# A change to a kernel

A Trainium2 kernel in raw Bass. Each change is traced through the code before it is run; then its result is given, and at the end why.

## The inputs

From the reference program:

~~~python
kernel_name = 'mk_macaron_d1_jaxref_r8_f4b648'
~~~

The reference program's inputs, by name, type and shape:

~~~text
L0_attn_x: float32 [4, 1024, 128]
L0_attn_wq: float32 [128, 128]
L0_attn_wk: float32 [128, 128]
L0_attn_wv: float32 [128, 256]
L0_attn_wg: float32 [128, 256]
L0_attn_wo: float32 [256, 128]
L0_ffn_w_freq_real: float32 [128, 128]
L0_ffn_w_freq_imag: float32 [128, 128]
L0_ffn_bias: float32 [128]
~~~

## The kernel

This version passes the check below. Lines that stand in the diff are not repeated here, as marked.

~~~python
import numpy as np
import concourse.bass as bass
from concourse import mybir
from contextlib import ExitStack
BATCHES, SEQ, D = 4, 1024, 128
HEADS, KEY, VAL = 8, 16, 32
PAIRS = HEADS // 2
CHUNK = 128
CHUNKS = SEQ // CHUNK
TILES = BATCHES * CHUNKS
QK = 2 * HEADS * KEY
VW = HEADS * VAL
VA = VAL + 1
# ... lines 14 to 20 stand in the diff
CONST_W = 770 + HEADS * VA
W_RE, W_IM, W_QKVG, W_O, W_BIAS = (
    slice(0, 128), slice(128, 256), slice(256, 256 + QK + 2 * VW),
    slice(1024, 1280), slice(1280, 1408))
WEIGHT_W = 1408
def macaron_kernel(nc: bass.Bass, xin: bass.AP, weights: bass.AP, consts: bass.AP,
                   rope: bass.AP, floor: bass.AP, out: bass.AP):
    fp32 = mybir.dt.float32
    ALU = mybir.AluOpType
    ACT = mybir.ActivationFunctionType
    AX = mybir.AxisListType
    ctx = ExitStack()
    with ctx:
        def sb(name, shape):
            return ctx.enter_context(nc.sbuf_tensor(name, shape, fp32))
        def bank(name):
            return ctx.enter_context(nc.psum_tensor(name, [128, 512], fp32))
        def sem(name):
            return ctx.enter_context(nc.semaphore(name))
        cst = sb("cst", [128, CONST_W])
        wts = sb("wts", [128, WEIGHT_W])
        rope_t = sb("rope_t", [128, CHUNKS, 2, QK])
        floor_t = sb("floor_t", [128, CHUNKS, HEADS])
        ident = cst[:, IDENT]
        a_t = sb("a_t", [128, 128])
        b_t = sb("b_t", [128, 128])
        m_raw = sb("m_raw", [128, 128])
        m_c = sb("m_c", [128, 128])
        w_c = sb("w_c", [128, QK + 2 * VW])
        half_bias = sb("half_bias", [128, 128])
        neg_half = sb("neg_half", [128, HEADS])
        x_in_t = sb("x_in_t", [128, STEP, 2 * D])
        xb = sb("xb", [128, 2, D])
        x1 = sb("x1", [128, STEP, D])
        x2 = sb("x2", [128, 2, D])
        xb2 = sb("xb2", [128, 2, D])
        x1t = sb("x1t", [128, CHUNK])
        x2t = sb("x2t", [128, CHUNK])
        bn = [sb(f"bn{n}", [128, 6]) for n in range(3)]
        mv = [sb(f"mv{n}", [128, 2]) for n in range(3)]
        ve = [sb(f"ve{n}", [128, 2, 1]) for n in range(3)]
        rs = [sb(f"rs{n}", [128, 2, 1]) for n in range(3)]
        term = sb("term", [128, 2, 2, QK])
        qk = sb("qk", [128, 2, QK])
        v_aug = sb("v_aug", [128, 2, HEADS, VA])
        sg = sb("sg", [128, 2, HEADS, VAL])
        k_t = sb("k_t", [128, CHUNK])
        q_pad = sb("q_pad", [128, 2, CHUNK])
        probs = [sb(f"probs{n}", [128, PAIRS, CHUNK]) for n in range(2)]
        state = sb("state", [128, BATCHES, HEADS * VA])
        d_state = sb("d_state", [128, HEADS * VA])
        osq = sb("osq", [128, HEADS, VAL])
        ssq = sb("ssq", [128, HEADS])
        ms = sb("ms", [128, HEADS])
# ... lines 75 to 81 stand in the diff
        ps_qk = bank("ps_qk")
        ps_vg = bank("ps_vg")
        ps_s0 = bank("ps_s0")
        ps_s1 = bank("ps_s1")
        ps_o = bank("ps_o")
        ps_t2 = bank("ps_t2")
        ps_t1 = bank("ps_t1")
        ps_f = bank("ps_f")
        ps_s = [ps_s0, ps_s1]
        o_v = ps_o[:, 0:HEADS * VA].rearrange("p (h d) -> p h d", h=HEADS)
        s_wts, s_cst, s_floor = sem("wts_in"), sem("cst_in"), sem("floor_in")
        s_rope = sem("rope_in")
        s_x = [sem(f"x_in{n}") for n in range(STEP)]
        s_setup_pe, s_setup_act, s_setup_pool = sem("setup_pe"), sem("setup_act"), sem("setup_pool")
        s_setup_dve = sem("setup_dve")
# ... lines 97 to 108 stand in the diff
        s_pair = [sem(f"pair_scored{n}") for n in range(2)]
        s_p = [sem(f"probs_ready{n}") for n in range(2)]
        s_bn = [sem(f"bn_stats{n}") for n in range(3)]
        s_mv = [sem(f"mean_var{n}") for n in range(3)]
        s_ve = [sem(f"var_eps{n}") for n in range(3)]
        s_rs = [sem(f"rstd_norm{n}") for n in range(3)]
# ... lines 115 to 129 stand in the diff
        @block.sync
        def _(sp):
            sp.dma_start(wts[:], weights).then_inc(s_wts, 16)
# ... lines 133 to 170 stand in the diff
        def _(pool):
            nc.gpsimd.memset(neg_half[:], -0.5)
            nc.gpsimd.memset(state[:], 0.0)
            nc.gpsimd.memset(v_aug[:, :, :, VAL:VA], 1.0).then_inc(s_setup_pool, 1)
            pool.wait_ge(s_wts, 16)
            nc.gpsimd.tensor_scalar(half_bias[:], wts[:, W_BIAS], 0.5, None,
                                    ALU.mult).then_inc(s_setup_pool, 1)
            pool.wait_ge(s_setup_pool, 2)
            def root(n, t, par):
                pool.wait_ge(s_ve[n], t + 1)
# ... lines 181 to 220 stand in the diff
        @block.scalar
        def _(act):
            act.wait_ge(s_setup_pe, 1)
            nc.scalar.copy(a_t[:], ps_qk[:, 0:128])
            nc.scalar.copy(b_t[:], ps_qk[:, 128:256]).then_inc(s_setup_act, 1)
            act.wait_ge(s_setup_pe, 2)
            nc.scalar.mul(m_raw[:], ps_qk[:, 256:384], 0.5 / D).then_inc(s_setup_act, 1)
            act.wait_ge(s_setup_pe, 3)
            nc.scalar.copy(w_c[:, 0:512], ps_vg[:])
            nc.scalar.copy(w_c[:, 512:768], ps_f[:, 0:256]).then_inc(s_setup_act, 1)
            act.wait_ge(s_setup_pe, 4)
# ... lines 232 to 267 stand in the diff
                                         scale=RMS_EPS ** 0.5).then_inc(s_osq, 1)
            run(act, slot)
        @block.vector
        def _(dve):
            nc.vector.memset(ps_s0[:], 0.0)
            nc.vector.memset(ps_s1[:], 0.0).then_inc(s_setup_dve, 1)
            def norm(n, src, t, par):
                nc.vector.bn_stats(bn[n][:], src).then_inc(s_bn[n], 1)
                dve.wait_ge(s_bn[n], t + 1)
                dve.sem_inc(s_dve_held, 1)
                nc.vector.bn_aggr(mv[n][:], bn[n][:]).then_inc(s_mv[n], 1)
                dve.wait_ge(s_mv[n], t + 1)
                nc.vector.tensor_scalar(ve[n][:, par, :], mv[n][:, 1:2], LN_EPS, None,
                                        ALU.add).then_inc(s_ve[n], 1)
            def masked(n, c):
                dve.wait_ge(s_sc[n], c + 1)
                nc.vector.tensor_tensor(
                    probs[n][:], ps_s[n][:].rearrange("p (h i) -> p h i", h=PAIRS),
# ... lines 286 to 317 stand in the diff
                    src = ps_qk[:, 0:QK]
                    swapped = src.rearrange("p (m two) -> p m two", two=2)[:, :, ::-1]
                    nc.vector.scalar_tensor_tensor(term[:, par, 0, :], src, rs[1][:, par, :],
                                                   rope_t[:, bass.ds(ch, 1), 0, :],
                                                   ALU.mult, ALU.mult)
                    nc.vector.scalar_tensor_tensor(
                        term[:, par, 1, :].rearrange("p (m two) -> p m two", two=2), swapped,
# ... lines 325 to 361 stand in the diff
        @block.tensor
        def _(pe):
            mm = nc.tensor.matmul
            pe.wait_ge(s_wts, 16)
            pe.wait_ge(s_cst, 16)
            w_re, w_im = wts[:, W_RE], wts[:, W_IM]
            cos_m, sin_m, neg_sin = cst[:, COS_M], cst[:, SIN_M], cst[:, NEG_SIN_M]
            mm(ps_qk[:, 0:128], w_re, cos_m, start=True, stop=False)
            mm(ps_qk[:, 0:128], w_im, sin_m, start=False, stop=True)
            mm(ps_qk[:, 128:256], w_im, cos_m, start=True, stop=False)
            mm(ps_qk[:, 128:256], w_re, neg_sin, start=False, stop=True).then_inc(s_setup_pe, 1)
            pe.wait_ge(s_setup_act, 1)
            mm(ps_qk[:, 256:384], a_t[:], cos_m, start=True, stop=False)
            mm(ps_qk[:, 256:384], b_t[:], neg_sin, start=False, stop=True).then_inc(s_setup_pe, 1)
            mm(ps_vg[:], cst[:, CENTRE], wts[:, W_QKVG.start:W_QKVG.start + 512], start=True, stop=True)
            mm(ps_f[:, 0:256], cst[:, CENTRE], wts[:, W_QKVG.start + 512:W_QKVG.stop],
               start=True, stop=True).then_inc(s_setup_pe, 1)
            pe.wait_ge(s_setup_act, 2)
            mm(ps_qk[:, 384:512], cst[:, CENTRE], m_raw[:], start=True, stop=True).then_inc(s_setup_pe, 1)
            pe.wait_ge(s_setup_act, 4)
            pe.wait_ge(s_setup_dve, 1)
            pe.wait_ge(s_setup_pool, 2)
            def scores(pair):
                ps = ps_s[pair % 2][:].rearrange("p (h i) -> p h i", h=PAIRS)
                rows, at = slice(32 * pair, 32 * pair + 32), 2 * (pair // 2)
                for j in range(0, CHUNK, 32):
                    last = mm(ps[j:j + 32, at:at + 2, j:CHUNK], k_t[rows, j:j + 32],
                              q_pad[rows, :, j:CHUNK], start=True, stop=True)
                return last
            def weigh(n, par):
                for h in range(PAIRS):
                    pair, parity = n + 2 * (h // 2), h % 2
                    at = parity * PAIRS + pair
                    for i in range(0, CHUNK, 64):
                        last = mm(ps_o[i:i + 64, at * VA:(at + 1) * VA], probs[n][:, h, i:i + 64],
                                  v_aug[:, par, at, :], start=False, stop=(n == 1),
# ... lines 398 to 480 stand in the diff
    n = np.arange(D)
    ang = 2.0 * np.pi * ((n[:, None] * n[None, :]) % D) / D
    heads = np.arange(HEADS)
    order = np.concatenate([heads[0::2], heads[1::2]])
    cst = np.zeros((128, CONST_W), f)
    cst[:, COS_M], cst[:, SIN_M], cst[:, NEG_SIN_M] = np.cos(ang), np.sin(ang), -np.sin(ang)
    cst[:, CENTRE] = np.eye(D) - 1.0 / D
    cst[:, IDENT] = np.eye(128)
    cst[:, CAUSAL] = n[:, None] <= n[None, :]
    cst[:, BLOCK] = (n[:, None] // KEY == order[None, :]).repeat(VA, 1)
    cst[:, PARITY] = (n[:, None] // KEY) % 2 == np.arange(2)[None, :]
    lin = np.linspace(0.0, 1.0, KEY // 2).astype(f)
    angle = np.repeat(f(1.0) / np.power(f(10000.0), lin), 2).astype(f)
    pos = np.arange(SEQ, dtype=f)
    turn = (pos[:, None] * angle[None, :]).astype(f).astype(np.float64)
    cos, sin = np.cos(turn), np.sin(turn) * np.where(np.arange(KEY) % 2, 1.0, -1.0)
    decay = np.log1p(-np.power(2.0, -5.0 - heads)).astype(f).astype(np.float64)
    grow = np.exp(pos.astype(np.float64)[:, None] * decay[None, :])
    rope = np.empty((SEQ, 2, 2, HEADS, KEY), np.float64)
    for n_, tab in enumerate((cos, sin)):
        rope[:, n_, 0] = tab[:, None, :] * grow[:, :, None]
        rope[:, n_, 1] = tab[:, None, :] / grow[:, :, None] * KEY ** -0.5
    rope = rope.reshape(CHUNKS, CHUNK, 2 * QK).astype(f)
    rows = np.cumsum(grow, axis=0)[:, order]
    floor = (rows * RMS_EPS).reshape(CHUNKS, CHUNK, HEADS).transpose(1, 0, 2)
    return cst, rope, np.ascontiguousarray(floor).astype(f)
def kernel(L0_attn_x, L0_attn_wq, L0_attn_wk, L0_attn_wv, L0_attn_wg, L0_attn_wo,
           L0_ffn_w_freq_real, L0_ffn_w_freq_imag, L0_ffn_bias):
    import concourse.bacc as bacc
    from concourse.bass_utils import run_bass_kernel_spmd
    def by_parity(w):
        return w.reshape(-1, PAIRS, 2, VAL).transpose(0, 2, 1, 3).reshape(-1, VW)
    x = np.asarray(L0_attn_x).reshape(BATCHES, CHUNKS, CHUNK, D).transpose(1, 0, 2, 3)
    x = x.reshape(TILES, CHUNK, D)
    xin = np.ascontiguousarray(np.concatenate([x, x.transpose(0, 2, 1)], axis=2))
    wo = by_parity(np.asarray(L0_attn_wo).T).T.reshape(2, 128, D).transpose(1, 0, 2).reshape(128, 2 * D)
    weights = np.ascontiguousarray(np.concatenate([
        np.asarray(L0_ffn_w_freq_real), np.asarray(L0_ffn_w_freq_imag),
        np.asarray(L0_attn_wq), np.asarray(L0_attn_wk),
        by_parity(np.asarray(L0_attn_wv)), by_parity(np.asarray(L0_attn_wg)), wo,
        np.repeat(np.asarray(L0_ffn_bias).reshape(1, D), 128, axis=0)], axis=1))
    cst, rope, floor = constants()
    nc = bacc.Bacc("TRN2", target_bir_lowering=False, num_devices=1)
    arrays = {"xin": xin, "weights": weights, "consts": cst, "rope": rope, "row_floor": floor}
    aps = [nc.dram_tensor(n, v.shape, mybir.dt.float32, kind="ExternalInput").ap()
           for n, v in arrays.items()]
    out = nc.dram_tensor("out", (TILES, CHUNK, D), mybir.dt.float32, kind="ExternalOutput").ap()
    macaron_kernel(nc, *aps, out)
    got = run_bass_kernel_spmd(nc, [arrays], core_ids=[0]).results[0]["out"]
    return got.reshape(CHUNKS, BATCHES, CHUNK, D).transpose(1, 0, 2, 3).reshape(BATCHES, SEQ, D)
~~~

## The check

Each version is built for the chip and then run in the instruction-level simulator with its race detector on. The run must end, and the outputs must be finite and agree with the reference within bounds. A version can fail by a data race, a semaphore race, a deadlock, NaN or inf, wrong values, a read of memory that it has not written, or a refusal by the build. The simulator fills memory that was never written with NaN and refuses most reads of bytes that still belong to an earlier tile.

## Change 1, to the kernel above

~~~diff
--- before.py
+++ after.py
@@ -14,7 +14,7 @@
 LN_EPS = 1e-5
 RMS_EPS = 1e-5
 STEP = BATCHES
-DEPTH = 3
+DEPTH = 5
 COS_M, SIN_M, NEG_SIN_M, CENTRE, IDENT, CAUSAL, BLOCK, PARITY = (
     slice(0, 128), slice(128, 256), slice(256, 384), slice(384, 512), slice(512, 640),
     slice(640, 768), slice(768, 768 + HEADS * VA), slice(768 + HEADS * VA, 770 + HEADS * VA))
@@ -75,7 +75,7 @@
         den = sb("den", [128, HEADS])
         w8 = sb("w8", [128, HEADS])
         rstd = sb("rstd", [128, HEADS, 1])
-        gate = sb("gate", [128, HEADS, VAL])
+        og = sb("og", [128, 2, HEADS, VAL])
         y = sb("y", [128, HEADS * VAL])
         y_t = sb("y_t", [128, 2, CHUNK])
         res = sb("res", [128, 2, D])
@@ -97,12 +97,12 @@
         s_dve_held, s_pe_held = sem("dve_held"), sem("pe_held")
         s_out = [sem(f"out_stored{n}") for n in range(2)]
         (s_f1, s_x1, s_xb, s_x1t_ps, s_x1t, s_qk_ps, s_vg_ps, s_term, s_qk, s_v, s_sg,
-         s_qkt_ps, s_qkt, s_o, s_osq, s_ms, s_den, s_w8, s_rstd, s_gate, s_y, s_yt_ps, s_yt,
+         s_qkt_ps, s_qkt, s_o, s_osq, s_ms, s_den, s_w8, s_rstd, s_og, s_y, s_yt_ps, s_yt,
          s_wo, s_x2, s_xb2, s_x2t_ps, s_x2t, s_st_ps, s_dst, s_st, s_f2, s_res) = [sem(n) for n in (
              "f1_done", "x1_ready", "xb_ready", "x1t_in_psum", "x1t_ready", "qk_in_psum",
              "vg_in_psum", "rope_terms", "qk_ready", "v_ready", "silu_ready", "qkt_in_psum",
              "qkt_ready", "o_done", "o_squares", "o_mean_sq", "den_ready", "w8_ready",
-             "rstd_ready", "gate_ready", "y_ready", "yt_in_psum", "yt_ready", "wo_done",
+             "rstd_ready", "gated", "y_ready", "yt_in_psum", "yt_ready", "wo_done",
              "x2_ready", "xb2_ready", "x2t_in_psum", "x2t_ready", "dstate_in_psum",
              "dstate_masked", "state_ready", "f2_done", "res_ready")]
         s_sc = [sem(f"scores_done{n}") for n in range(2)]
@@ -115,15 +115,18 @@
         def ge(eng, s, value):
             if not isinstance(value, int) or value > 0:
                 eng.wait_ge(s, value)
+        def upto(t):
+            return min(t + 1, TILES) if isinstance(t, int) else t + 1
         def run(eng, slot):
-            for i in range(2):
-                for u in range(STEP):
-                    slot(i, u, lambda lag: i * STEP + u >= lag)
+            for s in range(2 * STEP):
+                slot(s // STEP, s % STEP, lambda lag: 0 <= s - lag < TILES)
             with eng.Fori(2, CHUNKS) as i:
                 for u in range(STEP):
                     slot(i, u, lambda lag: True)
-            for u in range(DEPTH):
-                slot(CHUNKS, u, lambda lag: u < lag)
+            for s in range(TILES, TILES + DEPTH):
+                slot(s // STEP, s % STEP, lambda lag: 0 <= s - lag < TILES)
+        def tiles(i, u):
+            return [i * STEP + u - lag for lag in range(DEPTH + 1)]
         def chunk_of(i, n):
             return i + n // BATCHES
         block = ctx.enter_context(nc.Block())
@@ -133,38 +136,37 @@
             sp.dma_start(cst[:], consts).then_inc(s_cst, 16)
             for n in range(STEP):
                 sp.dma_start(x_in_t[:, n, :], xin[n, :, :]).then_inc(s_x[n], 16)
-            sp.dma_start(rope_t[:, 0, :, :], rope[0, :, :].rearrange("p (s n) -> p s n", s=2)).then_inc(s_rope, 16)
+            sp.dma_start(rope_t[:, 0, :, :],
+                         rope[0, :, :].rearrange("p (s n) -> p s n", s=2)).then_inc(s_rope, 16)
             sp.dma_start(floor_t[:, :, :], floor).then_inc(s_floor, 16)
-            def slot(i, u, loads, stores):
-                if loads and u == 0:
+            def slot(i, u, tables, loads, stores):
+                _, a, _, _, _, e = tiles(i, u)
+                if tables and u == 0:
                     c = chunk_of(i, 0)
                     sp.wait_ge(s_rope, c * 16 + 16)
                     sp.dma_start(rope_t[:, bass.ds(c + 1, 1), :, :],
                                  rope[bass.ds(c + 1, 1), :, :].rearrange("o p (s n) -> p o s n", s=2)
                                  ).then_inc(s_rope, 16)
                 if loads:
-                    t = i * STEP + u
-                    sp.wait_ge(s_bn[0], t + 1)
-                    sp.wait_ge(s_xb, t + 1)
-                    sp.wait_ge(s_f1, t + 1)
-                    sp.dma_start(x_in_t[:, u, :],
-                                 xin[bass.ds(t + STEP, 1), :, :].rearrange("o p n -> (o p) n")
-                                 ).then_inc(s_x[u], 16)
+                    sp.wait_ge(s_bn[0], a + 1)
+                    sp.wait_ge(s_xb, a + 1)
+                    sp.wait_ge(s_f1, a + 1)
+                    at = (u - 1) % STEP
+                    sp.dma_start(x_in_t[:, at, :],
+                                 xin[bass.ds(a + STEP, 1), :, :].rearrange("o p n -> (o p) n")
+                                 ).then_inc(s_x[at], 16)
                 if stores:
-                    d = i * STEP + u - 3
-                    sp.wait_ge(s_res, d + 1)
-                    sp.dma_start(out[bass.ds(d, 1), :, :].rearrange("o p n -> (o p) n"),
-                                 res[:, (u - 3) % 2, :]).then_inc(s_out[(u - 3) % 2], 16)
-            for i in range(2):
-                for u in range(STEP):
-                    slot(i, u, True, i * STEP + u >= DEPTH)
+                    par = (u - 5) % 2
+                    sp.wait_ge(s_res, e + 1)
+                    sp.dma_start(out[bass.ds(e, 1), :, :].rearrange("o p n -> (o p) n"),
+                                 res[:, par, :]).then_inc(s_out[par], 16)
+            for s in range(2 * STEP):
+                slot(s // STEP, s % STEP, True, s >= 1, s >= DEPTH)
             with sp.Fori(2, CHUNKS - 1) as i:
                 for u in range(STEP):
-                    slot(i, u, True, True)
-            for u in range(STEP):
-                slot(CHUNKS - 1, u, False, True)
-            for u in range(DEPTH):
-                slot(CHUNKS, u, False, True)
+                    slot(i, u, True, True, True)
+            for s in range(TILES - STEP, TILES + DEPTH):
+                slot(s // STEP, s % STEP, False, s - 1 + STEP < TILES, True)
             for n in range(2):
                 sp.wait_ge(s_out[n], 16 * (TILES // 2))
         @block.gpsimd
@@ -181,40 +183,44 @@
                 nc.gpsimd.tensor_tensor(rs[n][:, par, :], ve[n][:, par, :], neg_half[:, 0:1],
                                         ALU.pow).then_inc(s_rs[n], 1)
             def slot(i, u, on):
-                a, b, c, d = (i * STEP + u - lag for lag in range(4))
-                if on(3):
+                p, a, b, c, d, e = tiles(i, u)
+                if on(5):
+                    par = (u - 5) % 2
+                    ge(pool, s_res, e - 1)
+                    root(2, e, par)
+                    pool.wait_ge(s_x2, e + 1)
+                    nc.gpsimd.tensor_tensor(xb2[:, par, :], x2[:, par, :], half_bias[:],
+                                            ALU.add).then_inc(s_xb2, 1)
+                if on(4):
                     pool.wait_ge(s_w8, d + 1)
                     nc.gpsimd.tensor_tensor(rstd[:, :, 0], w8[:], neg_half[:],
                                             ALU.pow).then_inc(s_rstd, 1)
                     pool.wait_ge(s_rstd, d + 1)
-                    pool.wait_ge(s_sg, d + 1)
-                    ge(pool, s_y, d)
-                    nc.gpsimd.tensor_tensor(gate[:], sg[:, (u - 3) % 2, :, :],
+                    pool.wait_ge(s_og, d + 1)
+                    ge(pool, s_yt_ps, d)
+                    nc.gpsimd.tensor_tensor(y[:].rearrange("p (h d) -> p h d", h=HEADS),
+                                            og[:, (u - 4) % 2, :, :],
                                             rstd[:].to_broadcast([128, HEADS, VAL]),
-                                            ALU.mult).then_inc(s_gate, 1)
+                                            ALU.mult).then_inc(s_y, 1)
+                if on(2):
+                    par = (u - 2) % 2
+                    pool.wait_ge(s_term, b + 1)
+                    ge(pool, s_st_ps, b - 1)
+                    nc.gpsimd.tensor_tensor(qk[:, par, :], term[:, par, 0, :],
+                                            term[:, par, 1, :], ALU.add).then_inc(s_qk, 1)
                 if on(0):
-                    ge(pool, s_x1, a - 1)
-                    root(0, a, u % 2)
+                    ge(pool, s_x1, p - 1)
+                    root(0, p, u % 2)
                     pool.wait_ge(s_x[u % STEP], chunk_of(i, u) * 16 + 16)
                     nc.gpsimd.tensor_tensor(xb[:, u % 2, :], x_in_t[:, u % STEP, 0:D],
                                             half_bias[:], ALU.add).then_inc(s_xb, 1)
+                if on(1):
                     ge(pool, s_sg, a - 1)
-                    root(1, a, u % 2)
-                if on(1):
-                    pool.wait_ge(s_term, b + 1)
-                    ge(pool, s_st_ps, b - 1)
-                    nc.gpsimd.tensor_tensor(qk[:, (u - 1) % 2, :], term[:, (u - 1) % 2, 0, :],
-                                            term[:, (u - 1) % 2, 1, :], ALU.add).then_inc(s_qk, 1)
-                if on(3):
-                    ge(pool, s_res, d - 1)
-                    root(2, d, (u - 3) % 2)
-                    pool.wait_ge(s_x2, d + 1)
-                    nc.gpsimd.tensor_tensor(xb2[:, (u - 3) % 2, :], x2[:, (u - 3) % 2, :],
-                                            half_bias[:], ALU.add).then_inc(s_xb2, 1)
-                if on(2):
+                    root(1, a, (u - 1) % 2)
+                if on(3):
                     pool.wait_ge(s_dst, c + 1)
                     pool.wait_ge(s_o, c + 1)
-                    bt = (u - 2) % BATCHES
+                    bt = (u - 3) % BATCHES
                     nc.gpsimd.tensor_tensor(state[:, bt, :], state[:, bt, :], d_state[:],
                                             ALU.add).then_inc(s_st, 1)
             run(pool, slot)
@@ -232,36 +238,41 @@
             nc.scalar.copy(m_c[:], ps_qk[:, 384:512]).then_inc(s_setup_act, 1)
             act.wait_ge(s_setup_pool, 2)
             def slot(i, u, on):
-                a, b, c, d = (i * STEP + u - lag for lag in range(4))
-                if on(1):
+                p, a, b, c, d, e = tiles(i, u)
+                if on(2):
                     act.wait_ge(s_x1t_ps, b + 1)
+                if on(5):
+                    act.wait_ge(s_x2t_ps, e + 1)
+                if on(2):
                     nc.scalar.copy(x1t[:], ps_t1[:, 0:CHUNK]).then_inc(s_x1t, 1)
-                    par = (u - 1) % 2
+                if on(5):
+                    nc.scalar.copy(x2t[:], ps_t1[:, CHUNK:2 * CHUNK]).then_inc(s_x2t, 1)
+                if on(2):
+                    par = (u - 2) % 2
                     act.wait_ge(s_vg_ps, b + 1)
                     act.wait_ge(s_rs[1], b + 1)
                     ge(act, s_st_ps, b - 1)
                     nc.scalar.activation(v_aug[:, par, :, 0:VAL],
                                          ps_vg[:, 0:VW].rearrange("p (h d) -> p h d", h=HEADS),
                                          ACT.Copy, scale=rs[1][:, par, :]).then_inc(s_v, 1)
-                    ge(act, s_gate, b - 1)
+                    ge(act, s_og, b - 1)
                     nc.scalar.activation(sg[:, par, :, :],
                                          ps_vg[:, VW:2 * VW].rearrange("p (h d) -> p h d", h=HEADS),
                                          ACT.Silu, scale=rs[1][:, par, :]).then_inc(s_sg, 1)
-                if on(3):
+                if on(2):
+                    act.wait_ge(s_qkt_ps, b + 1)
+                if on(4):
                     act.wait_ge(s_yt_ps, d + 1)
-                    nc.scalar.copy(y_t[:], ps_t2[:, 0:256].rearrange("p (n c) -> p n c", n=2)
-                                   ).then_inc(s_yt, 1)
-                if on(1):
-                    act.wait_ge(s_qkt_ps, b + 1)
+                if on(2):
                     for n in range(2):
                         nc.scalar.activation(q_pad[:, n, :], ps_t2[:, 0:CHUNK], ACT.Copy,
                                              scale=cst[:, PARITY.start + n:PARITY.start + n + 1])
                     nc.scalar.copy(k_t[:], ps_t2[:, CHUNK:2 * CHUNK]).then_inc(s_qkt, 1)
-                if on(3):
-                    act.wait_ge(s_x2t_ps, d + 1)
-                    nc.scalar.copy(x2t[:], ps_t1[:, 0:CHUNK]).then_inc(s_x2t, 1)
-                if on(2):
-                    act.wait_ge(s_o, c + 1)
+                if on(4):
+                    nc.scalar.copy(y_t[:], ps_t2[:, 2 * CHUNK:].rearrange("p (n c) -> p n c", n=2)
+                                   ).then_inc(s_yt, 1)
+                if on(3):
+                    act.wait_ge(s_og, c + 1)
                     ge(act, s_w8, c)
                     nc.scalar.activation(osq[:], o_v[:, :, 0:VAL], ACT.Square)
                     nc.scalar.activation(ssq[:], o_v[:, :, VAL], ACT.Square,
@@ -286,32 +297,41 @@
                     cst[:, CAUSAL].rearrange("p (o i) -> p o i", o=1).to_broadcast([128, PAIRS, CHUNK]),
                     ALU.mult).then_inc(s_p[n], 1)
             def slot(i, u, on):
-                a, b, c, d = (i * STEP + u - lag for lag in range(4))
+                p, a, b, c, d, e = tiles(i, u)
+                if on(4):
+                    dve.wait_ge(s_osq, d + 1)
+                    nc.vector.tensor_reduce(ms[:], osq[:], AX.X, ALU.add).then_inc(s_ms, 1)
+                    nc.vector.tensor_tensor(
+                        den[:], ssq[:],
+                        floor_t[:, bass.ds(chunk_of(i, u - 4), 1), :].rearrange("p o h -> p (o h)"),
+                        ALU.max).then_inc(s_den, 1)
+                    dve.wait_ge(s_ms, d + 1)
+                    dve.wait_ge(s_den, d + 1)
+                    ge(dve, s_rstd, d)
+                    nc.vector.scalar_tensor_tensor(w8[:], ms[:], 1.0 / VAL, den[:],
+                                                   ALU.mult, ALU.add).then_inc(s_w8, 1)
                 if on(0):
                     dve.wait_ge(s_x[u % STEP], chunk_of(i, u) * 16 + 16)
-                    norm(0, x_in_t[:, u % STEP, 0:D], a, u % 2)
-                if on(0):
+                    norm(0, x_in_t[:, u % STEP, 0:D], p, u % 2)
+                if on(1):
+                    par = (u - 1) % 2
                     dve.wait_ge(s_f1, a + 1)
                     dve.wait_ge(s_rs[0], a + 1)
                     dve.wait_ge(s_xb, a + 1)
-                    nc.vector.scalar_tensor_tensor(x1[:, u % STEP, :], ps_f[:, 0:D],
-                                                   rs[0][:, u % 2, :], xb[:, u % 2, :],
+                    nc.vector.scalar_tensor_tensor(x1[:, (u - 1) % STEP, :], ps_f[:, 0:D],
+                                                   rs[0][:, par, :], xb[:, par, :],
                                                    ALU.mult, ALU.add).then_inc(s_x1, 1)
+                if on(3):
+                    masked(0, c)
+                if on(1):
                     dve.wait_ge(s_x1, a + 1)
-                    norm(1, x1[:, u % STEP, :], a, u % 2)
-                if on(2):
-                    masked(0, c)
-                if on(3):
-                    dve.wait_ge(s_gate, d + 1)
-                    nc.vector.tensor_tensor(y[:].rearrange("p (h d) -> p h d", h=HEADS),
-                                            o_v[:, :, 0:VAL], gate[:], ALU.mult).then_inc(s_y, 1)
-                if on(2):
+                    norm(1, x1[:, (u - 1) % STEP, :], a, (u - 1) % 2)
+                if on(3):
                     masked(1, c)
-                if on(1):
-                    par = (u - 1) % 2
-                    if u == 1 and on(0):
-                        dve.wait_ge(s_rope, chunk_of(i, 0) * 16 + 16)
-                    ch = chunk_of(i, u - 1)
+                if on(2):
+                    par, ch = (u - 2) % 2, chunk_of(i, u - 2)
+                    if u == 2:
+                        dve.wait_ge(s_rope, ch * 16 + 16)
                     dve.wait_ge(s_qk_ps, b + 1)
                     dve.wait_ge(s_rs[1], b + 1)
                     ge(dve, s_qk, b - 1)
@@ -325,37 +345,34 @@
                         rs[1][:, par, :],
                         rope_t[:, bass.ds(ch, 1), 1, :].rearrange("p o (m two) -> p (o m) two", two=2),
                         ALU.mult, ALU.mult).then_inc(s_term, 1)
-                if on(3):
-                    dve.wait_ge(s_wo, d + 1)
-                    nc.vector.tensor_tensor(x2[:, (u - 3) % 2, :], ps_f[:, 0:D],
-                                            x1[:, (u - 3) % STEP, :], ALU.add).then_inc(s_x2, 1)
-                    dve.wait_ge(s_x2, d + 1)
-                    norm(2, x2[:, (u - 3) % 2, :], d, (u - 3) % 2)
-                if on(2):
+                if on(5):
+                    par = (u - 5) % 2
+                    dve.wait_ge(s_f2, e + 1)
+                    dve.wait_ge(s_rs[2], e + 1)
+                    dve.wait_ge(s_xb2, e + 1)
+                    ge(dve, s_out[par], 16 * (i * (STEP // 2) + (u - 5) // 2))
+                    nc.vector.scalar_tensor_tensor(res[:, par, :], ps_f[:, 0:D],
+                                                   rs[2][:, par, :], xb2[:, par, :],
+                                                   ALU.mult, ALU.add).then_inc(s_res, 1)
+                if on(3):
+                    dve.wait_ge(s_o, c + 1)
+                    dve.wait_ge(s_sg, c + 1)
+                    ge(dve, s_y, c - 1)
+                    nc.vector.tensor_tensor(og[:, (u - 3) % 2, :, :], o_v[:, :, 0:VAL],
+                                            sg[:, (u - 3) % 2, :, :], ALU.mult).then_inc(s_og, 1)
                     dve.wait_ge(s_st_ps, c + 1)
                     ge(dve, s_st, c)
                     nc.vector.tensor_tensor(d_state[:], ps_s0[:, 0:HEADS * VA],
                                             cst[:, BLOCK], ALU.mult).then_inc(s_dst, 1)
-                if on(3):
-                    dve.wait_ge(s_f2, d + 1)
-                    dve.wait_ge(s_rs[2], d + 1)
-                    dve.wait_ge(s_xb2, d + 1)
-                    ge(dve, s_out[(u - 3) % 2], 16 * (i * (STEP // 2) + (u - 3) // 2))
-                    nc.vector.scalar_tensor_tensor(res[:, (u - 3) % 2, :], ps_f[:, 0:D],
-                                                   rs[2][:, (u - 3) % 2, :], xb2[:, (u - 3) % 2, :],
-                                                   ALU.mult, ALU.add).then_inc(s_res, 1)
-                if on(2):
-                    dve.wait_ge(s_osq, c + 1)
-                    nc.vector.tensor_reduce(ms[:], osq[:], AX.X, ALU.add).then_inc(s_ms, 1)
-                    nc.vector.tensor_tensor(
-                        den[:], ssq[:],
-                        floor_t[:, bass.ds(chunk_of(i, u - 2), 1), :].rearrange("p o h -> p (o h)"),
-                        ALU.max).then_inc(s_den, 1)
-                    dve.wait_ge(s_ms, c + 1)
-                    dve.wait_ge(s_den, c + 1)
-                    ge(dve, s_rstd, c)
-                    nc.vector.scalar_tensor_tensor(w8[:], ms[:], 1.0 / VAL, den[:],
-                                                   ALU.mult, ALU.add).then_inc(s_w8, 1)
+                if on(4):
+                    par = (u - 4) % 2
+                    dve.wait_ge(s_wo, d + 1)
+                    ge(dve, s_x2t_ps, d - 1)
+                    ge(dve, s_xb2, d - 1)
+                    nc.vector.tensor_tensor(x2[:, par, :], ps_f[:, 0:D],
+                                            x1[:, (u - 4) % STEP, :], ALU.add).then_inc(s_x2, 1)
+                    dve.wait_ge(s_x2, d + 1)
+                    norm(2, x2[:, par, :], d, par)
             dve.wait_ge(s_cst, 16)
             dve.wait_ge(s_floor, 16)
             run(dve, slot)
@@ -398,83 +415,82 @@
                                   skip_group_check=True)
                 return last
             def slot(i, u, on):
-                a, b, c, d = (i * STEP + u - lag for lag in range(4))
-                if on(1):
-                    ge(pe, s_x2t, b - 2)
-                    pe.wait_ge(s_x1, b + 1)
-                    nc.tensor.transpose(ps_t1[:, 0:CHUNK], x1[:, (u - 1) % STEP, :],
-                                        ident).then_inc(s_x1t_ps, 1)
-                if on(2):
+                p, a, b, c, d, e = tiles(i, u)
+                if on(3):
+                    pe.wait_ge(s_qkt, c + 1)
                     ge(pe, s_dst, c)
-                    pe.wait_ge(s_qkt, c + 1)
                     ge(pe, s_p[1], c)
                     pe.sem_inc(s_pe_held, 1)
                     scores(0).then_inc(s_pair[0], 1)
                     scores(1).then_inc(s_pair[1], 1)
-                if on(0):
-                    ge(pe, s_res, a - 3)
-                    pe.wait_ge(s_x[u % STEP], chunk_of(i, u) * 16 + 16)
-                    mm(ps_f[:, 0:D], x_in_t[:, u % STEP, D:2 * D], m_c[:],
+                if on(2):
+                    ge(pe, s_x2t, e)
+                    pe.wait_ge(s_x1, b + 1)
+                    nc.tensor.transpose(ps_t1[:, 0:CHUNK], x1[:, (u - 2) % STEP, :],
+                                        ident).then_inc(s_x1t_ps, 1)
+                if on(5):
+                    pe.wait_ge(s_x2, e + 1)
+                    ge(pe, s_x2t, e)
+                    nc.tensor.transpose(ps_t1[:, CHUNK:2 * CHUNK], x2[:, (u - 5) % 2, :],
+                                        ident).then_inc(s_x2t_ps, 1)
+                if on(1):
+                    ge(pe, s_x2, upto(e))
+                    pe.wait_ge(s_x[(u - 1) % STEP], chunk_of(i, u - 1) * 16 + 16)
+                    mm(ps_f[:, 0:D], x_in_t[:, (u - 1) % STEP, D:2 * D], m_c[:],
                        start=True, stop=True).then_inc(s_f1, 1)
-                if on(2):
+                if on(3):
                     for n in range(2):
                         pe.wait_ge(s_pair[n], c + 1)
                         pe.sem_inc(s_pe_held, 1)
                         scores(2 + n).then_inc(s_sc[n], 1)
-                if on(1):
+                if on(2):
                     pe.wait_ge(s_x1t, b + 1)
                     ge(pe, s_term, b)
                     mm(ps_qk[:, 0:QK], x1t[:], w_c[:, 0:QK], start=True, stop=True).then_inc(s_qk_ps, 1)
                     ge(pe, s_sg, b)
                     mm(ps_vg[:], x1t[:], w_c[:, QK:], start=True, stop=True).then_inc(s_vg_ps, 1)
-                if on(3):
-                    pe.wait_ge(s_y, d + 1)
-                    ge(pe, s_qkt, d + 2 if not isinstance(d, int) else min(d + 2, TILES))
-                    nc.tensor.transpose(ps_t2[:, 0:CHUNK], y[:, 0:128], ident)
-                    nc.tensor.transpose(ps_t2[:, CHUNK:2 * CHUNK], y[:, 128:256],
-                                        ident).then_inc(s_yt_ps, 1)
-                if on(2):
-                    ge(pe, s_y, c)
+                if on(5):
+                    pe.wait_ge(s_x2t, e + 1)
+                    ge(pe, s_x1, upto(a))
+                    mm(ps_f[:, 0:D], x2t[:], m_c[:], start=True, stop=True).then_inc(s_f2, 1)
+                if on(3):
+                    ge(pe, s_osq, c)
                     ge(pe, s_st, c - 1)
-                    bt = (u - 2) % BATCHES
+                    bt = (u - 3) % BATCHES
                     half = PAIRS * VA
                     for n in range(2):
                         mm(ps_o[:, n * half:(n + 1) * half], q_pad[:, n, :],
                            state[:, bt, n * half:(n + 1) * half], start=(n == 0), stop=False,
                            skip_group_check=True)
                     pe.wait_ge(s_v, c + 1)
-                    pe.wait_ge(s_p[0], c + 1)
-                    weigh(0, (u - 2) % 2)
-                if on(3):
+                    for n in range(2):
+                        pe.wait_ge(s_p[n], c + 1)
+                        last = weigh(n, (u - 3) % 2)
+                    last.then_inc(s_o, 1)
+                if on(2):
+                    pe.wait_ge(s_qk, b + 1)
+                    ge(pe, s_yt, upto(d - 1))
+                    nc.tensor.transpose(ps_t2[:, 0:CHUNK], qk[:, (u - 2) % 2, 0:128], ident)
+                    nc.tensor.transpose(ps_t2[:, CHUNK:2 * CHUNK], qk[:, (u - 2) % 2, 128:256],
+                                        ident).then_inc(s_qkt_ps, 1)
+                if on(4):
+                    pe.wait_ge(s_y, d + 1)
+                    ge(pe, s_qkt, upto(b - 1))
+                    nc.tensor.transpose(ps_t2[:, 2 * CHUNK:3 * CHUNK], y[:, 0:128], ident)
+                    nc.tensor.transpose(ps_t2[:, 3 * CHUNK:4 * CHUNK], y[:, 128:256],
+                                        ident).then_inc(s_yt_ps, 1)
+                if on(3):
+                    mm(ps_s0[:, 0:HEADS * VA], qk[:, (u - 3) % 2, 128:256], v_aug[:, (u - 3) % 2, :, :],
+                       start=True, stop=True).then_inc(s_st_ps, 1)
+                if on(4):
                     pe.wait_ge(s_yt, d + 1)
-                    if on(0):
-                        pe.wait_ge(s_x1, a + 1)
-                    else:
-                        ge(pe, s_res, d)
+                    ge(pe, s_x1, upto(a))
+                    ge(pe, s_res, upto(e))
                     for n in range(2):
                         last = mm(ps_f[:, 0:D], y_t[:, n, :],
                                   wts[:, W_O.start + n * 128:W_O.start + (n + 1) * 128],
                                   start=(n == 0), stop=(n == 1))
                     last.then_inc(s_wo, 1)
-                if on(2):
-                    pe.wait_ge(s_p[1], c + 1)
-                    weigh(1, (u - 2) % 2).then_inc(s_o, 1)
-                if on(1):
-                    pe.wait_ge(s_qk, b + 1)
-                    ge(pe, s_yt, b - 1)
-                    nc.tensor.transpose(ps_t2[:, 0:CHUNK], qk[:, (u - 1) % 2, 0:128], ident)
-                    nc.tensor.transpose(ps_t2[:, CHUNK:2 * CHUNK], qk[:, (u - 1) % 2, 128:256],
-                                        ident).then_inc(s_qkt_ps, 1)
-                if on(3):
-                    pe.wait_ge(s_x2, d + 1)
-                    nc.tensor.transpose(ps_t1[:, 0:CHUNK], x2[:, (u - 3) % 2, :],
-                                        ident).then_inc(s_x2t_ps, 1)
-                if on(2):
-                    mm(ps_s0[:, 0:HEADS * VA], qk[:, (u - 2) % 2, 128:256], v_aug[:, (u - 2) % 2, :, :],
-                       start=True, stop=True).then_inc(s_st_ps, 1)
-                if on(3):
-                    pe.wait_ge(s_x2t, d + 1)
-                    mm(ps_f[:, 0:D], x2t[:], m_c[:], start=True, stop=True).then_inc(s_f2, 1)
             run(pe, slot)
 def constants():
     f = np.float32
~~~

### Trace

1. Hunks in order.
- DEPTH goes from 3 to 5.
- `gate` gives way to `og` [128, 2, HEADS, VAL], 1 KiB more per partition. `s_gate` becomes `s_og`, in the same place of the tuple, with the name "gated".
- `run` becomes a flat count s with `0 <= s - lag < TILES`. `upto` and `tiles` are new: p, a, b, c, d, e = s, s-1, ..., s-5.
- SP: refills move to tile a (slot `(u - 1) % STEP`), stores to tile e.
- Pool: `y` is now made here from `og` and `rstd`, and the order changes.
- ACT: paired waits stand before the copies of `ps_t1` and `ps_t2`. `osq` waits on `s_og`.
- DVE: w8 moves to lag 4 at the front, og to lag 3, x2 to lag 4, res to lag 5.
- PE: every lag is shifted, `y` uses columns 256:512 of `ps_t2`, and x2 uses columns 128:256 of `ps_t1`.

2. Trip counts. The slots are s = 0..7, then i = 2..7 (s = 8..31), then s = 32..36. At s = 36, e = 31; at s = 8, e = 3, so the loop's `True` is right for every lag. The lambda is called at once, so its captured s is current. `tiles` returns six items, and every unpack takes six.

3. SP. The first refill is at s=1: a=0, tile 4 into slot 0. The last is at s=28: `27 + 4 < 32`, tile 31 into slot 3. The waits on `s_bn[0]`, `s_xb` and `s_f1` at a+1 cover the three readers of that slot. PE's `s_x[(u - 1) % STEP]` value at u=0 is `chunk_of(i, -1)` = i-1, giving 16*i, which is tile a's load. The next load on that semaphore starts only after f1 of a, so no wait can be met by parts of two loads. Rope: s = 0, 4, ..., 24 load chunks 1..7, each after the previous reached its full count. DVE waits at u=2 with ch=i, the first tile of chunk i. At s = 32 and 33, ch = 8 + (-2)//4 = 7 and 7, loaded by then. Stores: res waits for `16 * (2i + (u-5)//2)`, which is e//2 earlier stores of that parity. At s=7 that is 16, for tile 0. Correct.

4. Within the slots `ps_f` has three writers: f1 of a, f2 of e, wo of d. Can one overwrite an unread result? Within a slot f2 waits `s_x1` at a+1, while wo waits `s_x1` and `s_res` at e+1. The next f1 waits `s_x2` at its e+1, which is the previous slot's d. For s < 5 that last wait is skipped: at s=2, f1 of tile 1 follows `pe.wait_ge(s_x1, b + 1)` = 1 on the same queue, so x1 of tile 0 has been read; s=3 and 4 go likewise. At s=33 there is no f1, and f2 of 28 follows `s_x2 >= 29`. The `min` in `upto` caps s_x1 at 32. The bank is always handed over.

5. `ps_t1`: the bank matters, not the columns. The Trainium skill's PSUM page says that two engines in one bank and quadrant collide even at disjoint columns. PE transposes x1 of b, then x2 of e; ACT waits both `s_x1t_ps` and `s_x2t_ps` before either copy. PE's next slot waits `s_x2t` at its e, both copies done. While e <= 0 the previous x1t copy was already awaited before the QK matmul. At s=34..36 only x2 remains, and its own `ge(pe, s_x2t, e)` guards it.

6. `ps_t2`: ACT waits `s_qkt_ps` and `s_yt_ps` before the q_pad, k_t and y_t copies. PE's QK transpose waits `s_yt` at d (tile d-1), and `s_qkt` at c+1 stood earlier in the slot, so the previous copies are finished. At s=4, qkt of tile 1 is awaited by c+1 = 2. At s=35, y of 31 meets `s_qkt >= 32`, and the previous yt was awaited for wo. No overlap of engines.

7. `ps_o`: PE writes o of c after `s_osq >= c`. ACT's squares wait `s_og`, so DVE's read comes first, then ACT's, then PE's. The group opens with one start, and state plus both weigh passes add to it. `ps_s0`: scores wait `s_dst >= c`; the d_state product follows `s_p[0] >= c + 1`. `ps_qk` and `ps_vg` wait `s_term` and `s_sg` at b. All are ordered.

8. `og`, `y`, `sg`. DVE writes og after `s_o`, `s_sg` at c+1 and `s_y` at c-1 (Pool done with tile c-2). One operand is in PSUM, one in SBUF, legal on VectorE. Pool reads og after `s_og` at d+1 and writes y after `s_yt_ps >= d`; all its operands are in SBUF. ACT rewrites sg after `s_og >= b - 1`. Algebra: (o·silu)·rstd equals o·(silu·rstd), with the head order unchanged.

9. Other buffers reused by parity.
- x2: d-2 is freed by `s_x2t_ps` and `s_xb2` at d-1.
- x1: four slots; slot s writes index (s-1)%4 and later reads s%4, and tile a-4 was read by x2 one slot before, after wo, and DVE awaited `s_x2` for that tile there.
- rs[0] and xb: `s_x1 >= p-1`. rs[2] and xb2: `s_res >= e-1`.
- rs[1]: `s_sg >= a-1` covers ACT. DVE's term also reads it; is Pool ordered after that? Pool's `s_term >= b + 1` stands before root(1) in the same slot and covers tile a-1.
- ve[1]: DVE awaited `s_rs[1]` for tile a-2 in the previous slot's term. ve[0] is freed by x1's wait, ve[2] by res's.
- osq and ssq: `s_w8 >= c` frees tile c-1. w8: `s_rstd >= d`.
- qk and v_aug: `s_st_ps >= b-1`. term: `s_qk >= b-1`.
- x1t, x2t, k_t, q_pad, y_t: ACT writes after a transpose that PE issued behind the last reading matmul, and the TensorE page states that matmuls complete in program order.
- d_state: `s_st >= c`. state: Pool waits `s_o`.

10. Cycles of waits in slot s. DVE's w8 of d needs osq from ACT's slot s-1. Pool then makes xb2 of e (ve[2] from DVE's slot s-1) and y of d. PE: scores, both transposes (x2 from DVE s-1), f1; DVE's x1 of a needs f1 and Pool's xb from s-1. ACT copies x1t and x2t; PE does QK and VG, then f2 after x1. DVE's term feeds Pool's qk, then PE's transpose. DVE's res of e needs f2, root(2) and xb2, all earlier. og of c needs o, which PE issues ahead of its wait on qk. ACT's combined wait on qkt and yt needs y, already made by Pool. PE's wo needs yt, x1 and res, all reachable. st comes before wo, as DVE's dst comes before x2. No edge points to a later slot. In the tail, s=33 drops a and s=34 drops b, together with both the waits and the increments.

11. Indices and leftovers. The floor chunk `chunk_of(i, u - 4)` = i-1 matches d, with i=1 first at s=4, giving row 0. `ms`, `den` and w8 have waits for their reads. Every printed use of `gate` and `s_gate` is gone. The body of `weigh` is unchanged except where printed.

12. Weighing. No fault was followed to a failure. The riskiest new access is the shared `ps_t1` bank with two transposes per slot, closed by `act.wait_ge(s_x2t_ps, e + 1)` ahead of both copies and `ge(pe, s_x2t, e)` before the next transpose. Next is the warm-up of `ps_f`, closed by `pe.wait_ge(s_x1, b + 1)`. The forecast is that the version should build, run to its end and agree with the reference.

Verdict before the run: it passes the check (chance of passing: 88 in 100).

### Result

The version passed the check.

## Why change 1 passed

A near version deadlocked:

~~~text
DeadlockException: Deadlock detected!
simulate(): machine quiescent with 5 timeline(s) still parked — deadlock:
  Core 0: SP waits for an instruction of its own.
  The program has branches, so an instruction said to be still to come may never run.
  Core 0: SP is stuck at I-73 (DMACopy, kernel.py:147): rope_in (Sem103) is 16 and must be >= 32. SP I-73 (DMACopy, kernel.py:147) would add 16, but SP is stuck at it; 1 more instruction would add to it.
[cut]
~~~

From that version to this one:

~~~diff
--- before.py
+++ after.py
@@ -140,7 +140,7 @@
                          rope[0, :, :].rearrange("p (s n) -> p s n", s=2)).then_inc(s_rope, 16)
             sp.dma_start(floor_t[:, :, :], floor).then_inc(s_floor, 16)
-            def slot(i, u, loads, stores):
+            def slot(i, u, tables, loads, stores):
                 _, a, _, _, _, e = tiles(i, u)
-                if u == 0 and loads:
+                if tables and u == 0:
                     c = chunk_of(i, 0)
                     sp.wait_ge(s_rope, c * 16 + 16)
@@ -162,10 +162,10 @@
                                  res[:, par, :]).then_inc(s_out[par], 16)
             for s in range(2 * STEP):
-                slot(s // STEP, s % STEP, s >= 1, s >= DEPTH)
+                slot(s // STEP, s % STEP, True, s >= 1, s >= DEPTH)
             with sp.Fori(2, CHUNKS - 1) as i:
                 for u in range(STEP):
-                    slot(i, u, True, True)
+                    slot(i, u, True, True, True)
             for s in range(TILES - STEP, TILES + DEPTH):
-                slot(s // STEP, s % STEP, s - 1 + STEP < TILES and s % STEP > 0, True)
+                slot(s // STEP, s % STEP, False, s - 1 + STEP < TILES, True)
             for n in range(2):
                 sp.wait_ge(s_out[n], 16 * (TILES // 2))
~~~

The easiest place to break was the SP queue's start-up and tail. The refill of `x_in_t` now serves tile a, so it must be off at s=0, while the rope load must still run there. The code's rule is that each rope load in the chain waits for the one before: `sp.wait_ge(s_rope, c * 16 + 16)`. In this version the call passes `True` for `tables` separately from `s >= 1`. At s=0 SP waits for 16 and loads chunk 1, which takes `s_rope` to 32; s=4 then waits for 32 and loads chunk 2. Seven loads after the first one bring it to 128, the value that DVE's wait for chunk 7 needs.

The near version tested `if u == 0 and loads:` with `loads` false at s=0. Chunk 1 was never requested. At s=4 c is 1, and SP waited for 32 with `s_rope` at 16: the message's `rope_in (Sem103) is 16 and must be >= 32`, with SP stuck at the very instruction that would add.

Its tail also had `and s % STEP > 0`, which is false at s=28, the only tail slot with a refill due. Tile 31 would not have been loaded. That fault lay behind the first and was not run; here `s - 1 + STEP < TILES` alone lets it through.

The trace in hindsight. The forecast was right. Step 3 decided the part that the near run tests: it counted the first refill at s=1, the last at s=28 with tile 31, and rope loads at s = 0, 4, ..., 24 for chunks 1 to 7. Steps 4 to 9 closed the bank and buffer reuse, and step 10 the cycles of waits. Step 12 named the shared `ps_t1` bank as the riskiest access; the near run points to SP's rope chain instead. The pass supports the ordering in the simulator; a chip was not run.

To carry over. When a pipeline shift moves one load to a later lag, recheck every other load under the same flag at the first and last trips, and recount any semaphore chain in which a load waits for its predecessor.
